# A change to a kernel

A Trainium2 kernel in raw Bass for eight cores. Each change is traced through the code before it is run; then its result is given, and at the end why.

## The inputs

From the reference program:

~~~python
kernel_name = 'mk_decoder_preln_d2_seqx_r2_6e9c13'
~~~

The reference program's inputs, by name, type and shape, before any split over the cores:

~~~text
x: float32 [8, 100, 512]
ctx_768: float32 [8, 722, 384]
L0_attn_time_decay: float32 [512]
L0_attn_time_first: float32 [512]
L0_attn_w_tk: float32 [512, 512]
L0_attn_w_tv: float32 [512, 512]
L0_attn_w_tr: float32 [512, 512]
L0_attn_w_ck: float32 [512, 2048]
L0_attn_w_cv: float32 [2048, 512]
L0_attn_w_cr: float32 [512, 512]
L0_attn_ln1_g: float32 [512]
L0_attn_ln1_b: float32 [512]
L0_attn_ln2_g: float32 [512]
L0_attn_ln2_b: float32 [512]
L0_attn_mix_k: float32 [1, 1, 512]
L0_attn_mix_v: float32 [1, 1, 512]
L0_attn_mix_r: float32 [1, 1, 512]
L0_attn_cmix_k: float32 [1, 1, 512]
L0_attn_cmix_r: float32 [1, 1, 512]
L0_xattn_Wq: float32 [512, 512]
L0_xattn_bq: float32 [512]
L0_xattn_Wk: float32 [384, 512]
L0_xattn_bk: float32 [512]
L0_xattn_Wv: float32 [384, 512]
L0_xattn_bv: float32 [512]
L0_xattn_Wo: float32 [512, 512]
L0_xattn_bo: float32 [512]
L0_ffn_centroids: float32 [8, 512]
L0_ffn_W1: float32 [8, 512, 2048]
L0_ffn_b1: float32 [8, 2048]
L0_ffn_W2: float32 [8, 2048, 512]
L0_ffn_b2: float32 [8, 512]
L1_attn_weight_q: float32 [512, 512]
L1_attn_weight_k: float32 [512, 512]
L1_attn_weight_v: float32 [512, 512]
L1_attn_theta: float32 [512]
L1_xattn_Wq: float32 [512, 1024]
L1_xattn_Wk: float32 [384, 1024]
L1_xattn_Wv: float32 [384, 1024]
L1_xattn_Wo: float32 [1024, 512]
L1_xattn_bo: float32 [512]
L1_ffn_qweights: int32 [6, 512, 512]
L1_ffn_scales: float32 [6, 512, 32]
L1_ffn_biases: float32 [6, 512]
L1_ffn_lora_a: float32 [6, 32, 512]
L1_ffn_lora_b: float32 [6, 512, 32]
L1_ffn_ln_gamma: float32 [3, 512]
L1_ffn_ln_beta: float32 [3, 512]
~~~

## The kernel

This version passes the check below. Parts that the changes do not touch are left out, as marked.

~~~python
from contextlib import ExitStack
import concourse.bass as bass
from concourse import mybir
from concourse.alu_op_type import AluOpType as ALU
F32, F32R, I32 = mybir.dt.float32, mybir.dt.float32r, mybir.dt.int32
ACT = mybir.ActivationFunctionType
AX = mybir.AxisListType
CORES = 8
P = 128
B, S, C = 8, 100, 512
KC = C // P
NKV, CKV = 722, 384
KX = CKV // P
KH = NKV // 2
KPARTS = (slice(0, KH + KH % 2), slice(KH + KH % 2, NKV))
# ... lines 16 to 22 left out
GROUP, RANK = 16, 32
EPS, NEG_INF, CLAMP = 1e-5, -1e38, 1e4
RING = 7
PAIRS = 3
# ... lines 27 to 43 left out
def stream():
    blocks = [("w", n) for n in ("w_tk", "w_tv", "w_tr")] + [("kv", "Wk")]
    mlp = [("w", ("L0", second, s)) for second, s in mlp_order(1)]
# ... lines 47 to 55 left out
STREAM = stream()
AT = {b: i for i, b in enumerate(STREAM)}
class Steps:
    def __init__(self, eng, sem):
        self.eng, self.sem, self.n = eng, sem, 0
    def __call__(self, ins):
        ins.then_inc(self.sem, 1)
        self.n += 1
    def settle(self):
        self.eng.wait_ge(self.sem, self.n)
class Core:
    def __init__(self, nc, ctx, d):
        self.nc, self.d, self.ctx = nc, d, ctx
        self.sems = {}
        self.ps = ctx.enter_context(nc.psum_tensor("ps", [P, 8, 512], F32))
        sb = lambda n, shape, dt=F32: ctx.enter_context(nc.sbuf_tensor(n, shape, dt))
        self.sb = sb
# ... lines 73 to 91 left out
        self.load = [self.sem(f"block_load{i}") for i in range(RING)]
# ... lines 93 to 98 left out
        self.free = {}
    def shared(self, *all_wanted):
        sets = []
        for wanted in all_wanted:
# ... lines 103 to 107 left out
    def sem(self, name):
        if name not in self.sems:
            self.sems[name] = self.ctx.enter_context(self.nc.semaphore(name))
        return self.sems[name]
    def col(self, name, i=0, n=1):
        return self.par[:, COL[name] + i:COL[name] + i + n]
    def slot(self, b):
        return self.ring[:, b % RING]
    def wait_block(self, eng, b):
        eng.wait_ge(self.load[b % RING], self.loads[b])
    def load_block(self, sp, b):
        if b >= RING:
            sp.wait_ge(*self.free[b - RING])
        kind, what = STREAM[b]
        sem, d = self.load[b % RING], self.d
        if kind == "w":
            sp.dma_start(self.slot(b), d["w"][d["w_at"][what]].rearrange("p (k n) -> p k n", n=C)).then_inc(sem, 16)
        elif kind == "kv":
            sp.dma_start(self.slot(b)[:, 0:KX], d["kv"][d["kv_at"][what]].rearrange("p (k n) -> p k n", n=C)).then_inc(sem, 16)
        elif kind == "q":
            sp.dma_start(self.slot(b).bitcast(I32), d["qw"][what].rearrange("p (k n) -> p k n", n=C)).then_inc(sem, 16)
        else:
            n = P // GROUP
            for k in range(KC):
                part = d["scales"][what, n * k:n * k + n, :].unsqueeze(1).to_broadcast([n, GROUP, C])
                sp.dma_start(self.slot(b)[:, k], part).then_inc(sem, 16)
def spread(cols, n=S):
    return cols.unsqueeze(2).to_broadcast([cols.shape[0], cols.shape[1], n])
def norm(m, dve, own, src, dst, eps=EPS):
# ... lines 137 to 141 left out
    dve.tensor_scalar(m.mv[:, 1:2], m.mv[:, 1:2], eps, None, ALU.add).then_inc(m.sem("norm_var"), 1)
# ... lines 143 to 147 left out
def keep_warm(m, pe, bank, n):
    for _ in range(n):
        pe.matmul(m.ps[:, bank, 0:P], m.ident[:, :], m.ident[:, :], start=True, stop=True)
def to_channels(m, pe, src, bank, chunks=KC):
# ... lines 152 to 154 left out
def turned(m, bank, chunks=KC):
    return m.ps[:, bank, 0:chunks * S].rearrange("p (k s) -> p k s", s=S)
def linear_channels(m, pe, b, src, bank):
    m.wait_block(pe, b)
    for c in range(KC):
        for k in range(KC):
            last = pe.matmul(m.ps[:, bank, c * S:(c + 1) * S], m.slot(b)[:, k, c * P:(c + 1) * P], src[:, k, :],
                             start=k == 0, stop=k == KC - 1)
    return last
def linear_tokens(m, pe, b, src, bank, start=True, stop=True):
    m.wait_block(pe, b)
# ... lines 166 to 190 stand in the diff
        pe.wait_ge(m.sem("tm_ry"), 1)
# ... lines 192 to 202 stand in the diff
        act.wait_ge(m.sem("wkv_diff"), 1)
        act.activation(self.t[:, :, :, :], self.t[:, :, :, :], ACT.Exp).then_inc(m.sem("wkv_exp"), 1)
        act.wait_ge(m.sem("tm_mm"), 2)
        act.activation(self.v[:, :, :], turned(m, 1), ACT.Copy).then_inc(m.sem("tm_v"), 1)
        beside(1)
        act.wait_ge(m.sem("wkv_diff"), 2)
        act.activation(self.qq[:, :, :], self.qq[:, :, :], ACT.Ln).then_inc(m.sem("wkv_exp"), 1)
        beside(2)
# ... lines 211 to 213 left out
        act.activation(self.r[:, :, :], turned(m, 2), ACT.Exp, scale=-1.0).then_inc(m.sem("tm_v"), 1)
# ... lines 215 to 217 left out
        beside(4)
    def vector(self, dve, own):
        m = self.m
        own(dve.memset(self.h[:, :, 0:1], 0.0))
        own(dve.memset(self.mx[:, :, 0:1], NEG_INF))
        own(dve.memset(self.qq[:, :, 0:1], 1.0))
        own(dve.memset(self.aa[:, :, 0:1], 0.0))
        dve.wait_ge(m.sem("x_load"), 16)
        own(norm(m, dve, own, m.x[:, :], m.u[:, :]))
# ... lines 227 to 248 stand in the diff
        own.settle()
        for c in range(KC):
            own(dve.tensor_tensor_scan(mx[:, c, 1:], k_[:, c, :], m.col("time_decay", c).to_broadcast([P, S]), NEG_INF,
                                       ALU.max, ALU.add))
        own.settle()
        own(dve.tensor_tensor(top[:, :, :], mx[:, :, 0:S], k_[:, :, :], ALU.max))
        own.settle()
        own(dve.tensor_tensor(t[:, 0], mx[:, :, 0:S], top[:, :, :], ALU.subtract))
        own(dve.tensor_tensor(t[:, 1], k_[:, :, :], top[:, :, :], ALU.subtract))
# ... lines 258 to 294 left out
        own.settle()
        own(dve.reciprocal(top[:, :, :], top[:, :, :]))
        own(dve.tensor_tensor(f[:, 0], f[:, 0], f[:, 1], ALU.add))
        own.settle()
        dve.wait_ge(m.sem("tm_mm"), 3)
        dve.tensor_tensor(self.a[:, 0], f[:, 0], top[:, :, :], ALU.mult).then_inc(m.sem("tm_ry"), 1)
        dve.wait_ge(m.sem("tm_back"), 1)
        own(dve.tensor_tensor(m.u[:, :], m.ps[0:S, 3, :], m.u[:, :], ALU.add))
# ... lines 303 to 324 stand in the diff
    def high(self, act, i, part=slice(0, KC)):
# ... lines 326 to 344 stand in the diff
                                 stop=stop and k == KC - 1 and b == 1)
        return last
    def tensor(self, pe, beside):
        m, n = self.m, self.n
        for s in range(-2, n + self.lag - 2):
            if s + 2 < n:
                t = s + 2
                if t >= 2:
                    pe.wait_ge(self.sem("evac"), t - 1)
                self.product(pe, self.A_BANK + t % 2, m.xp, self.index[0, t], True, True).then_inc(self.sem("a_mm"), 1)
            if 0 <= s + 1 < n:
                t = s + 1
                pe.wait_ge(self.sem("evac"), t + 1)
                if t >= 2:
                    pe.wait_ge(self.sem("hb"), t - 1)
                to_channels(m, pe, self.hs[:, t % 2], self.T_BANK + t % 2).then_inc(self.sem("turn"), 1)
            beside(s)
            b = s - self.lag + 2
            if b >= 0:
                e, j = divmod(b, NJ)
                pe.wait_ge(self.sem("h_low"), b + 1)
                if j == 0 and e >= 2:
# ... lines 367 to 411 stand in the diff
        done = PAIRS
        def bias(t):
            dve.wait_ge(self.sem("turn"), t + 1)
            if t >= 2:
# ... lines 416 to 442 stand in the diff
            if s != 1 and done < blocks:
                self.low(dve, done)
                done += 1
            if s != 0 and t < n:
                bias(t)
            if s >= 0 and done < blocks:
# ... lines 449 to 455 stand in the diff
        finish(self.experts - 1)
    def gpsimd(self, pool, own, beside):
        for t in range(self.n):
            if t in self.fast:
                continue
            pool.wait_ge(self.sem("hg"), t + 1)
            if t >= 2:
                pool.wait_ge(self.sem("b_mm"), t - 1)
            own(pool.tensor_copy(self.hp[:, t % 2, 0], self.hg[:, t % 2]))
            own.settle()
            pool.tensor_tensor(self.hp[:, t % 2, 1], self.hg[:, t % 2], self.hp[:, t % 2, 0].bitcast(F32),
                               ALU.subtract).then_inc(self.sem("h_low"), 1)
            beside(t)
def split_tokens_scalar(m, act, src, ready, name):
    act.wait_ge(*ready)
    act.activation(m.xp[:, 0], src, ACT.Copy).then_inc(m.sem(f"{name}_x_high"), 1)
# ... lines 472 to 483 stand in the diff
        m.free[self.cr] = (m.sem("cm_cr"), 1)
    def tensor(self, pe, ahead):
        m = self.m
        pe.wait_ge(m.sem("cm_norm"), 1)
        to_channels(m, pe, m.xn, 3).then_inc(m.sem("cm_turn"), 1)
        ahead(pe)
# ... lines 490 to 511 stand in the diff
            act.activation(self.gate, m.ps[0:S, self.GATE_BANK, :], ACT.Exp, scale=-1.0).then_inc(m.sem("cm_exp"), 1)
        self.mlp.scalar(act, gate)
# ... lines 514 to 540 stand in the diff
            own(dve.reciprocal(self.gate, self.gate))
            own.settle()
        def finish(e):
            dve.wait_ge(m.sem("L0_b_mm"), NJ)
            own(dve.tensor_tensor(self.t[:, :], m.ps[0:S, WideMLP.Y_BANK, :], self.gate, ALU.mult))
            own.settle()
            own(dve.tensor_tensor(m.x[:, :], m.x[:, :], self.t[:, :], ALU.add))
            own.settle()
        self.mlp.vector(dve, finish, gate)
class KeysValues:
    def __init__(self, m, name, D, wk, wv, kt, vv, bias, banks, high=None):
        self.banks, self.highs = banks, high
        self.m, self.name, self.D, self.kt, self.vv, self.bias = m, name, D, kt, vv, bias
        self.w = wk + wv
        KG = 2 * KC
        self.groups = [("k", i, i, g) for i in range(len(wk)) for g in range(KG)]
        self.keys = len(self.groups)
        self.groups += [("v", i, len(wk) + i, r) for i in range(len(wv)) for r in range(KVC)]
        self.done = [max(g + 1 for g, group in enumerate(self.groups) if group[2] == b) for b in range(len(self.w))]
        for b, block in enumerate(self.w):
            m.free[block] = (m.sem(f"{name}_kv_mm"), self.done[b])
# ... lines 562 to 565 left out
    def high(self, act, b):
        m = self.m
        m.wait_block(act, self.w[b])
        if b >= 2:
            act.wait_ge(m.sem(f"{self.name}_kv_mm"), self.done[b - 2])
        act.activation(self.highs[:, b % 2], m.slot(self.w[b])[:, 0:KX], ACT.Copy).then_inc(m.sem(f"{self.name}_w_high"), 1)
    def low(self, dve, b):
        m = self.m
        dve.wait_ge(m.sem(f"{self.name}_w_high"), b + 1)
        dve.tensor_tensor(m.ring_low[:, self.w[b] % RING, 0:KX], m.slot(self.w[b])[:, 0:KX], self.highs[:, b % 2].bitcast(F32),
                          ALU.subtract).then_inc(m.sem(f"{self.name}_w_low"), 1)
    def tensor(self, pe, lo, hi):
# ... lines 578 to 582 left out
        for g in range(lo, hi):
            what, i, b, j = self.groups[g]
# ... lines 585 to 587 left out
            bank = self.banks[g % n]
# ... lines 589 to 598 left out
            for k in range(KX):
                for pw, pc in passes:
                    first, final = k == 0 and (pw, pc) == passes[0], k == KX - 1 and (pw, pc) == passes[-1]
                    if what == "k":
                        n, c = divmod(j, KC)
                        part = KPARTS[n]
# ... lines 605 to 610 left out
    def scalar(self, act, lo, hi):
        m = self.m
        for g in range(lo, hi):
            what, i, _, j = self.groups[g]
            act.wait_ge(m.sem(f"{self.name}_kv_mm"), g + 1)
            bank = self.banks[g % len(self.banks)]
            if what == "k":
                n, c = divmod(j, KC)
                part = KPARTS[n]
                to, of = self.kt[:, i * KC + c, part], m.ps[:, bank, 0:part.stop - part.start]
                if self.bias:
                    ins = act.activation(to, of, ACT.Identity, bias=m.col("bk", c))
                else:
                    ins = act.activation(to, of, ACT.Copy)
            else:
                if g == self.keys:
                    act.wait_ge(m.sem(f"{self.name}_pad"), 1)
                hs, n = C // self.D, self.rows(j)
                ins = act.activation(self.vv[0:n, j, i * hs:(i + 1) * hs, :],
                                     m.ps[0:n, bank, :].rearrange("p (h d) -> p h d", d=self.D), ACT.Copy)
            ins.then_inc(m.sem(f"{self.name}_kv"), 1)
    def vector_pad(self, dve):
        dve.memset(self.vv[:, KVC - 1], 0.0).then_inc(self.m.sem(f"{self.name}_pad"), 1)
class Attention:
    S_BANK, T_BANK, O_BANK = 0, 4, 6
    LAG_T, LAG_O = 3, 4
    def __init__(self, m, name, D, kv, clip, pick):
        self.m, self.name, self.D, self.kv, self.clip, self.pick = m, name, D, kv, clip, pick
        self.parts = H * D // C
    def sem(self, n):
        return self.m.sem(f"{self.name}_{n}")
# ... lines 642 to 648 left out
    def tensor(self, pe, fill):
# ... lines 650 to 660 left out
        def turn(h):
# ... lines 662 to 669 left out
            last.then_inc(self.sem("turn"), 1)
# ... lines 671 to 677 left out
        pe.wait_ge(self.sem("kv"), self.kv.keys)
        for i in range(H + self.LAG_O):
# ... lines 680 to 683 left out
            if i == self.LAG_T:
                pe.wait_ge(self.sem("kv"), len(self.kv.groups))
# ... lines 686 to 688 left out
            if i == H + self.LAG_O - 1:
# ... lines 690 to 693 left out
                pe.transpose(m.ps[0:H, self.T_BANK, 0:S], m.rec[:, :], m.ident[0:S, 0:S]).then_inc(self.sem("rec_turn"), 1)
# ... lines 695 to 703 left out
    def scalar(self, act, extra=None):
        m = self.m
        def evac(h):
            act.wait_ge(self.sem("turn"), h + 1)
            if h >= 2:
                act.wait_ge(self.sem("o_mm"), h - 1)
            act.activation(m.pt[:, h % 2].rearrange("p (n k) s -> p n (k s)", n=2),
                           m.ps[:, self.turn_bank(h):self.turn_bank(h) + 2, 0:3 * S], ACT.Copy).then_inc(self.sem("pt"), 1)
# ... lines 712 to 717 left out
                    act.wait_ge(self.sem("turn"), i - PROBS + 1)
# ... lines 719 to 729 left out
            act.activation(m.spread[:, i * KC:(i + 1) * KC], turned(m, self.S_BANK + i), ACT.Copy).then_inc(self.sem("spread"), 1)
    def vector(self, dve, own, extra=None):
# ... lines 732 to 748 left out
        def evac(h):
            dve.wait_ge(self.sem("turn"), h + 1)
            if h >= 2:
                dve.wait_ge(self.sem("o_mm"), h - 1)
            dve.tensor_copy(m.pt[:, h % 2].rearrange("p (n k) s -> p n (k s)", n=2),
                            m.ps[:, self.turn_bank(h):self.turn_bank(h) + 2, 0:3 * S]).then_inc(self.sem("pt"), 1)
# ... lines 755 to 769 left out
        for i in range(self.parts):
            dve.wait_ge(self.sem("spread"), i + 1)
            part = slice(i * KC, (i + 1) * KC)
            ins = dve.tensor_tensor(m.ot[:, part], turned(m, self.O_BANK + i), m.spread[:, part], ALU.mult)
            if self.clip:
                own(ins)
                own.settle()
                ins = dve.tensor_tensor(m.ot[:, part], m.ot[:, part], spread(m.col("bv", 0, KC)), ALU.add)
            ins.then_inc(self.sem("ot"), 1)
class CrossAttention:
    def __init__(self, m, name, D, wq, wo, kv, biases, pick):
        self.m, self.name, self.D, self.wq, self.wo, self.biases = m, name, D, wq, wo, biases
        self.core = Attention(m, name, D, kv, biases, pick)
        self.parts = len(wq)
        for i in range(self.parts):
            m.free[wq[i]] = (self.sem("q_mm"), i + 1)
            m.free[wo[i]] = (self.sem("out_mm"), i + 1)
    def sem(self, n):
        return self.m.sem(f"{self.name}_{n}")
# ... lines 789 to 795 left out
            pe.wait_ge(self.sem("kv"), self.core.kv.last_use(Attention.O_BANK + i))
# ... lines 797 to 802 left out
    def scalar(self, act, fill, extra):
        m = self.m
        act.wait_ge(self.sem("x_turn"), 1)
        act.activation(m.xt[:, :, :], turned(m, 3), ACT.Copy).then_inc(self.sem("xt"), 1)
        fill()
        self.core.scalar(act, extra)
    def vector(self, dve, own, extra=None):
# ... lines 810 to 827 left out
class Experts:
    def __init__(self, m, sb, mlp):
        self.m, self.mlp = m, mlp
        self.cen = sb("cen", [P, KC, E])
        self.b2 = sb("b2", [E, C])
        self.before = sb("before", [S, E, E])
        self.sc, self.rank = (sb(n, [S, E]) for n in ("gate_sc", "gate_rank"))
        self.cmp, self.eq = (sb(n, [S, E, E]) for n in ("gate_cmp", "gate_eq"))
        self.den = sb("gate_den", [S, 1])
        self.gt = sb("gate_t", [E, S])
# ... lines 838 to 841 left out
        sp.dma_start(self.before[:, :, :], m.d["before"]).then_inc(m.sem("gate_load"), 16)
# ... lines 843 to 861 left out
    def scalar(self, act):
        m = self.m
        split_tokens_scalar(m, act, turned(m, 3), (m.sem("moe_x_turn"), 1), "moe")
        act.activation(m.xt[:, :, :], turned(m, 3), ACT.Copy).then_inc(m.sem("moe_xt"), 1)
        act.wait_ge(m.sem("gate_mm"), 1)
        act.activation(self.sc[:, :], m.ps[0:S, 7, 0:E], ACT.Exp, scale=-1.0).then_inc(m.sem("gate_exp"), 1)
        act.wait_ge(m.sem("a_exp"), H)
        act.activation(m.nmax[:, 0], m.low_clamp[:, :], ACT.Gelu)
        self.mlp.scalar(act)
    def gpsimd(self, pool, own, beside):
        self.mlp.gpsimd(pool, own, beside)
    def gpsimd_ahead(self, pool):
        for i in range(PAIRS):
            self.mlp.low(pool, i)
    def vector(self, dve, own, at_end):
# ... lines 877 to 881 left out
        def step(ins):
# ... lines 883 to 907 left out
        def finish(e):
            if e == E - 1:
                at_end()
            dve.wait_ge(m.sem("moe_b_mm"), NJ * (e + 1))
            if e > 0:
                dve.wait_ge(m.sem("moe_y"), e)
            dve.scalar_tensor_tensor(m.x[:, :], m.ps[0:S, WideMLP.Y_BANK + e % 2, :], rank[:, e:e + 1], m.x[:, :],
                                     ALU.mult, ALU.add).then_inc(m.sem("moe_y"), 1)
        self.mlp.vector(dve, finish, biases)
        dve.wait_ge(m.sem("moe_y"), E)
class Retention:
    def __init__(self, m, sb, q, k):
        self.m, self.q, self.k = m, q, k
        self.theta = sb("theta", [P, KC])
        self.decay = sb("decay", [S, S])
        self.st = sb("ret_s", [S, S])
        self.blocks = [AT["w", n] for n in ("rq", "rk", "rv")]
        for i, b in enumerate(self.blocks):
            m.free[b] = (m.sem("ret_mm"), i + 1)
    def sync(self, sp):
        sp.dma_start(self.decay[:, :], self.m.d["decay"]).then_inc(self.m.sem("decay_load"), 16)
    def tensor(self, pe, between):
# ... lines 930 to 937 left out
        linear_tokens(m, pe, self.blocks[2], m.xt, 2).then_inc(m.sem("ret_mm"), 1)
# ... lines 939 to 948 left out
    def scalar(self, act, between):
        m = self.m
        act.activation(self.theta[:, :], m.col("theta", 0, KC), ACT.Exp, scale=0.0).then_inc(m.sem("ret_theta"), 1)
        between(0)
        act.wait_ge(m.sem("ret_turn"), 1)
        act.activation(m.xt[:, :, :], turned(m, 3), ACT.Copy).then_inc(m.sem("ret_xt"), 1)
        between(1)
        act.wait_ge(m.sem("ret_mm"), 3)
        act.activation(m.o[:, 0:C], m.ps[0:S, 2, :], ACT.Copy).then_inc(m.sem("ret_v"), 1)
    def vector(self, dve, own, after_norm):
# ... lines 959 to 962 left out
        for i, to in enumerate((self.q, self.k)):
            dve.wait_ge(m.sem("ret_mm"), i + 1)
            dve.tensor_tensor(to[:, :, :], turned(m, i), spread(self.theta[:, :]), ALU.mult).then_inc(m.sem("ret_qk"), 1)
        dve.wait_ge(m.sem("decay_load"), 16)
        dve.wait_ge(m.sem("ret_s_mm"), 1)
        dve.tensor_tensor(self.st[:, :], m.ps[0:S, 3, 0:S], self.decay[:, :], ALU.mult).then_inc(m.sem("ret_s"), 1)
# ... lines 969 to 971 left out
class Quantised:
    HALF = 7.5
    Y_BANK, Z_BANK, T_BANK, WARM_BANK = 0, 2, 3, 7
    def __init__(self, m, la, lb, z):
        self.m, self.la, self.lb, self.z = m, la, lb, z
        self.q = [AT["q", i] for i in range(LAYERS)]
        self.s = [AT["scale", i] for i in range(LAYERS)]
        for i in range(LAYERS):
            m.free[self.q[i]] = (m.sem("f_mm"), i + 1)
            m.free[self.s[i]] = (m.sem("f_weight"), i + 1)
    def sync(self, sp):
        m = self.m
        sp.wait_ge(m.sem("a_out_mm"), 1)
        sp.wait_ge(m.sem("moe_b_mm"), E * NJ)
        sp.dma_start(self.la[:, :, :, :], m.d["lora_a"]).then_inc(m.sem("lora_load"), 16)
        sp.dma_start(self.lb[:, :, :], m.d["lora_b"]).then_inc(m.sem("lora_load"), 16)
    def weight(self, dve, i, part=slice(0, KC)):
# ... lines 989 to 993 left out
        ins = dve.scalar_tensor_tensor(q, q.bitcast(I32), 7.5, m.slot(self.s[i])[:, part], ALU.subtract, ALU.mult)
        if part.stop == KC:
            ins.then_inc(m.sem("f_weight"), 1)
    def tensor(self, pe):
        m = self.m
        pe.wait_ge(m.sem("lora_load"), 32)
        for i in range(LAYERS):
            even, bank = i % 2 == 0, self.Y_BANK + i % 2
            if even:
# ... lines 1003 to 1005 left out
                to_channels(m, pe, m.xn if i == 0 else m.u, self.T_BANK).then_inc(m.sem("f_turn"), 1)
                keep_warm(m, pe, self.WARM_BANK, 3)
                pe.wait_ge(m.sem("f_xt"), i // 2 + 1)
            else:
                keep_warm(m, pe, self.WARM_BANK, 10)
                pe.wait_ge(m.sem("f_norm"), i // 2 + 1)
                to_channels(m, pe, m.xn, self.T_BANK).then_inc(m.sem("f_turn"), 1)
# ... lines 1013 to 1025 left out
            pe.matmul(m.ps[0:S, bank, :], self.z[:, :], self.lb[:, i, :], start=False, stop=True).then_inc(m.sem("f_mm"), 1)
    def scalar(self, act):
        m = self.m
        for i in range(LAYERS):
            act.wait_ge(m.sem("f_turn"), i + 1)
            if i % 2 == 0:
                act.activation(m.xt[:, :, :], turned(m, self.T_BANK), ACT.Copy).then_inc(m.sem("f_xt"), 1)
            else:
                for k in range(KC):
                    g = (i // 2) * KC + k
                    act.activation(m.xt[:, k, :], m.ps[:, self.T_BANK, k * S:(k + 1) * S], ACT.Gelu, scale=m.col("gamma", g),
                                   bias=m.col("beta", g)).then_inc(m.sem("f_gelu"), 1)
            act.wait_ge(m.sem("f_z_mm"), i + 1)
            act.activation(self.z[0:RANK, :], m.ps[0:RANK, self.Z_BANK, 0:S], ACT.Copy).then_inc(m.sem("f_z"), 1)
    def vector(self, dve, own):
# ... lines 1041 to 1044 left out
        dve.tensor_scalar(self.lb[:, :, :], self.lb[:, :, :], self.HALF, None, ALU.mult).then_inc(m.sem("f_lora"), 1)
# ... lines 1046 to 1048 left out
        for i in range(LAYERS):
            bank = m.ps[0:S, self.Y_BANK + i % 2, :]
# ... lines 1051 to 1053 left out
            if i % 2 == 0:
                norm(m, dve, own, bank, m.xn[:, :], EPS * self.HALF ** 2).then_inc(m.sem("f_norm"), 1)
# ... lines 1056 to 1058 left out
            elif i < LAYERS - 1:
                dve.scalar_tensor_tensor(m.u[:, :], bank, 1 / self.HALF, m.u[:, :], ALU.mult, ALU.add).then_inc(m.sem("f_h"), 1)
                dve.wait_ge(m.sem("f_h"), i // 2 + 2)
            else:
                dve.scalar_tensor_tensor(m.x[:, :], bank, 1 / self.HALF, m.x[:, :], ALU.mult, ALU.add).then_inc(m.sem("f_out"), 1)
def build(nc, d):
    with ExitStack() as ctx:
        m = Core(nc, ctx, d)
        sb = m.sb
        (pairs,), (kt1, vv1) = m.shared([("pairs", [P, PAIRS, 2, KC, C], F32R)],
                                      [("kt1", [P, 2 * KC, NKV], F32), ("vv1", [P, KVC, H, 64], F32)])
# ... lines 1070 to 1075 left out
        mixes, (m.ot, m.qh), (m.o, ret_q, ret_k) = m.shared(
            [(n, [P, 3, KC, S], F32) for n in ("tm_a", "tm_b")],
            [("ot", [P, 2 * KC, S], F32), ("qh", [P, H, S], F32)],
            [("o", [S, C], F32), ("ret_q", [P, KC, S], F32), ("ret_k", [P, KC, S], F32)])
        hidden, (kv_high, la) = m.shared([("hs", [S, 2, C], F32), ("hb", [P, 2, KC, S], F32), ("hg", [P, 2, KC, S], F32),
                                       ("hp", [P, 2, 2, KC, S], F32R)],
                                      [("kv_high", [P, 2, KX, C], F32R), ("la", [P, LAYERS, KC, RANK], F32)])
        m.spread = m.qh
# ... lines 1084 to 1090 stand in the diff
        ret = Retention(m, sb, ret_q, ret_k)
        kv1 = KeysValues(m, "b", 64, [AT["kv", f"xWk{i}"] for i in range(2)], [AT["kv", f"xWv{i}"] for i in range(2)], kt1, vv1, False, (6, 7, 4, 5), kv_high)
        x1 = CrossAttention(m, "b", 64, [AT["w", f"xWq{i}"] for i in range(2)], [AT["w", f"xWo{i}"] for i in range(2)], kv1, False, pick)
        ffn = Quantised(m, la, lb, z)
        HALVES = slice(0, KC // 2), slice(KC // 2, KC)
        N0, N1 = len(kv0.groups), len(kv1.groups)
        CUTS = (0, 3, 4, 6, 8, N1 - 4)
        def heads_load(sp, i):
            sp.dma_start(m.bo_row[:, :], d["bo"][i:i + 1].to_broadcast([S, C])).then_inc(m.sem(f"bo_load{i}"), 16)
            sp.dma_start(pick[:, 0:(i + 1) * KC], d[f"pick{i}"]).then_inc(m.sem(f"pick_load{i}"), 16)
        with nc.Block() as block:
            @block.sync
            def _(sp):
# ... lines 1104 to 1117 stand in the diff
                after = AT["kv", "xWv1"]
                for b in range(RING, len(STREAM)):
                    m.load_block(sp, b)
                    if b == after:
                        sp.wait_ge(m.sem("a_out_mm"), 1)
                        heads_load(sp, 1)
                        ffn.sync(sp)
                sp.wait_ge(m.sem("f_out"), 1)
                sp.dma_start(d["out"], m.x[:, :]).then_inc(m.sem("store"), 16)
# ... lines 1127 to 1136 stand in the diff
                keep_warm(m, pe, 7, 12)
                moe.tensor(pe)
                pe.wait_ge(m.sem("moe_y"), E - 1)
                ret.tensor(pe, lambda pe, i: kv1.tensor(pe, CUTS[i], CUTS[i + 1]))
                x1.tensor(pe, lambda i: kv1.tensor(pe, *((N1 - 4, N1 - 2), (N1 - 2, N1))[i]))
                keep_warm(m, pe, ffn.WARM_BANK, 12)
                ffn.tensor(pe)
# ... lines 1144 to 1159 stand in the diff
                    if 4 <= i < 4 + 4 * PAIRS and i % 4 < 2:
                        moe.mlp.high(act, i // 4 - 1, HALVES[i % 2])
                tm.scalar(act, beside_scans)
                cmix.scalar(act, lambda: kv0.scalar(act, 9, 11))
                kv0.scalar(act, 11, N0 - 1)
# ... lines 1165 to 1176 left out
                kv1.high(act, 3)
                kv1.scalar(act, kv1.done[1], N1 - 4)
                x1.scalar(act, lambda: kv1.scalar(act, N1 - 4, N1 - 2), lambda i: kv1.scalar(act, N1 - 2, N1) if i == 1 else None)
                ffn.scalar(act)
            @block.gpsimd
            def _(pool):
                own = Steps(pool, m.sem("pool_own"))
                pool.memset(m.power[:, :], -0.5).then_inc(m.sem("power"), 1)
# ... lines 1185 to 1194 stand in the diff
                moe.gpsimd_ahead(pool)
                inverse_deviation(m, pool, 5)
                def split_context(t):
                    k, low = divmod(t - 4, 2)
                    if not 0 <= k < KX:
                        return
                    if low:
                        own.settle()
# ... lines 1203 to 1233 left out
def kernel(**inputs):
# ... lines 1235 to 1242 left out
    L0, X0, F0, R1, X1, F1 = "L0_attn_", "L0_xattn_", "L0_ffn_", "L1_attn_", "L1_xattn_", "L1_ffn_"
# ... lines 1244 to 1250 left out
    for i in range(2):
        part = slice(i * C, (i + 1) * C)
        named |= {f"x{n}{i}": a[X1 + n][:, part] for n in ("Wq", "Wk", "Wv")} | {f"xWo{i}": a[X1 + "Wo"][part]}
    def block(what):
# ... lines 1255 to 1258 left out
        part = slice(j * C, (j + 1) * C)
        first, last = (a[L0 + "w_ck"], a[L0 + "w_cv"]) if name == "L0" else (a[F0 + "W1"][e], a[F0 + "W2"][e])
# ... lines 1261 to 1284 left out
    own = [{"x": np.ascontiguousarray(a["x"][c]),
            "ctx": np.ascontiguousarray(a["ctx_768"][c].reshape(NKV, KX, P).transpose(2, 1, 0))} for c in range(CORES)]
# ... lines 1287 to 1294 left out
~~~

## The check

Each version is built for the chip and then run in the instruction-level simulator with its race detector on. The run must end, and the outputs must be finite and agree with the reference within bounds. A version can fail by a data race, a semaphore race, a deadlock, NaN or inf, wrong values, a read of memory that it has not written, or a refusal by the build. The simulator fills memory that was never written with NaN and refuses most reads of bytes that still belong to an earlier tile. The race detector takes semaphore waits and drains, with what follows from them, as order. Queue order serves between TensorE's matmuls and transposes, except in the row-tile case below; on another engine it does not order a compute instruction's write after an earlier compute instruction's read, whatever the distance. It also counts as data races, when nothing orders them, two engines on one PSUM bank and 32-partition quadrant, reads included; two matmuls from different row tiles of one tiling mode into one bank and quadrant; and two Pool instructions in which different Q7 cores both read or both write the same 16 partitions, the cores being counted from each operand's start partition. A wait on an engine's compute instruction covers its earlier compute instructions. Most reads of SBUF or PSUM bytes last written under another tensor's name are refused, padding included.

## Change 1, to the kernel above

~~~diff
--- before.py
+++ after.py
@@ -166,25 +166,31 @@
     for k in range(KC):
         last = pe.matmul(m.ps[0:S, bank, :], src[:, k, :], m.slot(b)[:, k, :], start=start and k == 0, stop=stop and k == KC - 1)
     return last
+def mix_tokens(m, dve, own, h, step, wanted, done):
+    own.settle()
+    own(dve.tensor_tensor(step, h[:, :, 1:], h[:, :, 0:S], ALU.subtract))
+    own.settle()
+    for to, mix in wanted:
+        for k in range(KC):
+            dve.scalar_tensor_tensor(to[:, k], step[:, k], m.col(mix, k), h[:, k, 0:S], ALU.mult, ALU.add).then_inc(m.sem(done), 1)
 class TimeMix:
     def __init__(self, m, sb, mixes, state):
         self.m = m
         self.h = sb("tm_h", [P, KC, S + 1])
-        self.keep = sb("tm_keep", [P, 3, KC])
         self.a, self.b = mixes
         self.k, self.v, self.r, self.mx, self.qq, self.aa, self.t, self.f, self.top = state
         self.blocks = [AT["w", n] for n in ("w_tk", "w_tv", "w_tr")]
         for i, b in enumerate(self.blocks):
             m.free[b] = (m.sem("tm_mm"), i + 1)
-    def tensor(self, pe, beside):
+    def tensor(self, pe):
         m = self.m
         pe.wait_ge(m.sem("const_load"), 16)
         keep_warm(m, pe, 7, 8)
         pe.wait_ge(m.sem("tm_norm"), 1)
         to_channels(m, pe, m.xn, 3).then_inc(m.sem("tm_turn"), 1)
-        beside()
+        keep_warm(m, pe, 7, 12)
         for i, b in enumerate(self.blocks):
-            pe.wait_ge(m.sem("tm_mixed"), i + 1)
+            pe.wait_ge(m.sem("tm_mixed"), KC * (i + 1))
             linear_channels(m, pe, b, self.a[:, i], i).then_inc(m.sem("tm_mm"), 1)
     def tensor_back(self, pe):
         m = self.m
@@ -192,11 +198,6 @@
         for k in range(KC):
             last = pe.transpose(m.ps[0:S, 3, k * P:(k + 1) * P], self.a[:, 0, k, :], m.ident[:, :])
         last.then_inc(m.sem("tm_back"), 1)
-    def gpsimd(self, pool):
-        m = self.m
-        pool.wait_ge(m.sem("tm_h"), 1)
-        for i in range(3):
-            pool.tensor_tensor(self.b[:, i], self.h[:, :, 0:S], spread(self.keep[:, i]), ALU.mult).then_inc(m.sem("tm_old"), 1)
     def scalar(self, act, beside):
         m = self.m
         beside(0)
@@ -227,22 +228,12 @@
         own.settle()
         norm(m, dve, own, m.u[:, :], m.xn[:, :]).then_inc(m.sem("tm_norm"), 1)
         dve.wait_ge(m.sem("param_load"), 16)
-        own(dve.tensor_scalar(self.keep[:, :, :], m.col("mix_k", 0, 3 * KC).rearrange("p (i k) -> p i k", k=KC), -1.0, 1.0,
-                              ALU.mult, ALU.add))
         dve.wait_ge(m.sem("tm_turn"), 1)
         for k in range(KC):
-            ins = dve.tensor_scalar(self.h[:, k, 1:], m.ps[:, 3, k * S:(k + 1) * S], m.col("ln1_g", k), m.col("ln1_b", k),
-                                    ALU.mult, ALU.add)
-            if k < KC - 1:
-                own(ins)
-        own.settle()
-        ins.then_inc(m.sem("tm_h"), 1)
-        dve.wait_ge(m.sem("tm_h"), 1)
-        for i, n in enumerate(("mix_k", "mix_v", "mix_r")):
-            own(dve.tensor_tensor(self.a[:, i], self.h[:, :, 1:], spread(m.col(n, 0, KC)), ALU.mult))
-            own.settle()
-            dve.wait_ge(m.sem("tm_old"), i + 1)
-            dve.tensor_tensor(self.a[:, i], self.a[:, i], self.b[:, i], ALU.add).then_inc(m.sem("tm_mixed"), 1)
+            own(dve.tensor_scalar(self.h[:, k, 1:], m.ps[:, 3, k * S:(k + 1) * S], m.col("ln1_g", k), m.col("ln1_b", k),
+                                  ALU.mult, ALU.add))
+        mix_tokens(m, dve, own, self.h, self.b[:, 0], [(self.a[:, i], n) for i, n in enumerate(("mix_k", "mix_v", "mix_r"))],
+                   "tm_mixed")
         k_, t, f, mx, qq, aa, top = self.k, self.t, self.f, self.mx, self.qq, self.aa, self.top
         dve.wait_ge(m.sem("tm_mm"), 1)
         own(dve.tensor_copy(k_[:, :, :], turned(m, 0)))
@@ -303,22 +294,27 @@
         own.settle()
 class WideMLP:
     A_BANK, T_BANK, Y_BANK = 0, 2, 4
-    def __init__(self, m, name, experts, pairs, bufs, relu):
-        self.m, self.name, self.experts, self.pairs, self.relu = m, name, experts, pairs, relu
+    def __init__(self, m, name, experts, pairs, bufs, relu, plain=None):
+        self.m, self.name, self.experts, self.pairs, self.relu, self.plain = m, name, experts, pairs, relu, plain
         self.n = experts * NJ
+        self.whole = 2 if relu else 0
         self.fast = list(range(self.n)) if relu else [0, self.n - 2, self.n - 1]
         self.lag = 2 if relu else 3
-        self.early, self.late = ((-1, 1), (0,)) if relu else ((), ())
         self.order = mlp_order(experts)
         self.index = {o: i for i, o in enumerate(self.order)}
         self.raw = [AT["w", (name, second, s)] for second, s in self.order]
         self.hs, self.hb, self.hg, self.hp = bufs
         for i, b in enumerate(self.raw):
-            m.free[b] = (self.sem(f"w_low{i % PAIRS}"), i // PAIRS + 1)
+            m.free[b] = (self.sem("a_mm"), i + 1) if i < self.whole else self.split(i)
     def sem(self, n):
         return self.m.sem(f"{self.name}_{n}")
     def hidden(self, t):
         return (self.hb if self.relu else self.hg)[:, t % 2]
+    def split(self, i, what="low"):
+        n, at = divmod(i - self.whole, PAIRS)
+        return self.sem(f"w_{what}{at}"), n + 1
+    def pair(self, i):
+        return self.pairs[:, (i - self.whole) % PAIRS]
     def used(self, i):
         second, s = self.order[i]
         return (self.sem("b_mm") if second else self.sem("a_mm")), s + 1
@@ -326,19 +322,23 @@
         m = self.m
         if part.start == 0:
             m.wait_block(act, self.raw[i])
-            if i >= PAIRS:
+            if i >= PAIRS + self.whole:
                 act.wait_ge(*self.used(i - PAIRS))
-        ins = act.activation(self.pairs[:, i % PAIRS, 0, part], m.slot(self.raw[i])[:, part], ACT.Copy)
+        ins = act.activation(self.pair(i)[:, 0, part], m.slot(self.raw[i])[:, part], ACT.Copy)
         if part.stop == KC:
-            ins.then_inc(self.sem(f"w_high{i % PAIRS}"), 1)
+            ins.then_inc(self.split(i, "high")[0], 1)
     def low(self, eng, i):
         m = self.m
-        eng.wait_ge(self.sem(f"w_high{i % PAIRS}"), i // PAIRS + 1)
-        eng.tensor_tensor(self.pairs[:, i % PAIRS, 1], m.slot(self.raw[i]), self.pairs[:, i % PAIRS, 0].bitcast(F32),
-                          ALU.subtract).then_inc(self.sem(f"w_low{i % PAIRS}"), 1)
+        eng.wait_ge(*self.split(i, "high"))
+        eng.tensor_tensor(self.pair(i)[:, 1], m.slot(self.raw[i]), self.pair(i)[:, 0].bitcast(F32),
+                          ALU.subtract).then_inc(self.split(i)[0], 1)
     def product(self, pe, bank, src, i, start, stop):
-        pe.wait_ge(self.sem(f"w_low{i % PAIRS}"), i // PAIRS + 1)
-        w = self.pairs[:, i % PAIRS]
+        if i < self.whole:
+            return linear_tokens(self.m, pe, self.raw[i], self.plain, bank, start, stop)
+        if i == self.whole:
+            pe.wait_ge(self.m.sem(f"{self.name}_x_low"), 1)
+        pe.wait_ge(*self.split(i))
+        w = self.pair(i)
         for k in range(KC):
             for a, b in ((0, 0), (1, 0), (0, 1)):
                 last = pe.matmul(self.m.ps[0:S, bank, :], src[:, a, k, :], w[:, b, k, :], start=start and k == 0 and a == b,
@@ -367,45 +367,49 @@
                     pe.wait_ge(self.sem("y"), e - 1)
                 self.product(pe, self.Y_BANK + e % 2, self.hp[:, b % 2], self.index[1, b], j == 0, j == NJ - 1
                              ).then_inc(self.sem("b_mm"), 1)
-    def scalar(self, act, between=None):
-        m, n = self.m, self.n
+    def evac(self, act, t):
+        m = self.m
+        act.wait_ge(self.sem("a_mm"), t + 1)
+        if t >= 2:
+            act.wait_ge(self.sem("turn"), t - 1)
+        act.activation(self.hs[:, t % 2], m.ps[0:S, self.A_BANK + t % 2, :], ACT.Relu if self.relu else ACT.Copy
+                       ).then_inc(self.sem("evac"), 1)
+    def activate(self, act, t):
+        m = self.m
+        if t >= 2:
+            act.wait_ge(self.sem("h_low"), t - 1)
+        if self.relu:
+            act.wait_ge(self.sem("turn"), t + 1)
+            act.activation(self.hb[:, t % 2], turned(m, self.T_BANK + t % 2), ACT.Square).then_inc(self.sem("hb"), 1)
+        else:
+            act.wait_ge(self.sem("hb"), t + 1)
+            act.activation(self.hg[:, t % 2], self.hb[:, t % 2], ACT.Gelu).then_inc(self.sem("hg"), 1)
+        if t in self.fast:
+            if t >= 2:
+                act.wait_ge(self.sem("b_mm"), t - 1)
+            act.wait_ge(self.sem("hb" if self.relu else "hg"), t + 1)
+            act.activation(self.hp[:, t % 2, 0], self.hidden(t), ACT.Copy).then_inc(self.sem("h_high"), 1)
+    def split_vector(self, dve, t):
+        dve.wait_ge(self.sem("h_high"), self.fast.index(t) + 1)
+        if t > 0:
+            dve.wait_ge(self.sem("h_low"), t)
+        dve.tensor_tensor(self.hp[:, t % 2, 1], self.hidden(t), self.hp[:, t % 2, 0].bitcast(F32),
+                          ALU.subtract).then_inc(self.sem("h_low"), 1)
+    def scalar(self, act):
+        n = self.n
         blocks = len(self.order)
         done = PAIRS
-        def evac(t):
-            act.wait_ge(self.sem("a_mm"), t + 1)
-            if t >= 2:
-                act.wait_ge(self.sem("turn"), t - 1)
-            act.activation(self.hs[:, t % 2], m.ps[0:S, self.A_BANK + t % 2, :], ACT.Relu if self.relu else ACT.Copy).then_inc(self.sem("evac"), 1)
-        def activate(t):
-            if t >= 2:
-                act.wait_ge(self.sem("h_low"), t - 1)
-            if self.relu:
-                act.wait_ge(self.sem("turn"), t + 1)
-                act.activation(self.hb[:, t % 2], turned(m, self.T_BANK + t % 2), ACT.Square).then_inc(self.sem("hb"), 1)
-            else:
-                act.wait_ge(self.sem("hb"), t + 1)
-                act.activation(self.hg[:, t % 2], self.hb[:, t % 2], ACT.Gelu).then_inc(self.sem("hg"), 1)
-            if t in self.fast:
-                if t >= 2:
-                    act.wait_ge(self.sem("b_mm"), t - 1)
-                act.wait_ge(self.sem("hb" if self.relu else "hg"), t + 1)
-                act.activation(self.hp[:, t % 2, 0], self.hidden(t), ACT.Copy).then_inc(self.sem("h_high"), 1)
         for s in range(-2, n):
-            if s >= -1 and s not in self.late and (self.relu or s != 1) and done < blocks:
+            if s >= -1 and s != 1 and done < blocks:
                 self.high(act, done)
                 done += 1
             if s + 2 < n:
-                evac(s + 2)
-            if s >= 0 and s not in self.early and done < blocks:
+                self.evac(act, s + 2)
+            if s >= 0 and done < blocks:
                 self.high(act, done)
                 done += 1
             if 0 <= s + 1 < n:
-                activate(s + 1)
-            if s in self.early and done < blocks:
-                self.high(act, done)
-                done += 1
-            if s == -1 and between:
-                between()
+                self.activate(act, s + 1)
     def vector(self, dve, finish, beside):
         m, n = self.m, self.n
         blocks = len(self.order)
@@ -416,27 +420,7 @@
                 dve.wait_ge(self.sem("hg"), t - 1)
             dve.tensor_tensor(self.hb[:, t % 2], turned(m, self.T_BANK + t % 2), spread(m.col("b1", t * KC, KC)),
                               ALU.add).then_inc(self.sem("hb"), 1)
-        def split(t):
-            dve.wait_ge(self.sem("h_high"), self.fast.index(t) + 1)
-            if t > 0:
-                dve.wait_ge(self.sem("h_low"), t)
-            dve.tensor_tensor(self.hp[:, t % 2, 1], self.hidden(t), self.hp[:, t % 2, 0].bitcast(F32),
-                              ALU.subtract).then_inc(self.sem("h_low"), 1)
-        for s in range(-2, n if self.relu else -2):
-            t = s + 1
-            if s >= -1 and s not in self.late and done < blocks:
-                self.low(dve, done)
-                done += 1
-            if s in self.late and done < blocks:
-                self.low(dve, done)
-                done += 1
-            if t in self.fast:
-                split(t)
-            if (s >= 0 and s not in self.late or s in self.early) and done < blocks:
-                self.low(dve, done)
-                done += 1
-            beside(s)
-        for s in range(-1, -1 if self.relu else n):
+        for s in range(-1, n):
             t = s + 1
             if s == 0:
                 bias(t)
@@ -449,7 +433,7 @@
                 self.low(dve, done)
                 done += 1
             if t in self.fast:
-                split(t)
+                self.split_vector(dve, t)
             beside(s)
             if s > NJ and s % NJ == 1:
                 finish(s // NJ - 1)
@@ -472,12 +456,40 @@
 def split_tokens_vector(m, dve, src, name):
     dve.wait_ge(m.sem(f"{name}_x_high"), 1)
     dve.tensor_tensor(m.xp[:, 1], src, m.xp[:, 0].bitcast(F32), ALU.subtract).then_inc(m.sem(f"{name}_x_low"), 1)
+class NarrowMLP(WideMLP):
+    AHEAD = (2, 3)
+    def scalar(self, act, gate):
+        self.evac(act, 0)
+        self.high(act, 4)
+        self.evac(act, 1)
+        self.activate(act, 0)
+        gate()
+        self.evac(act, 2)
+        self.high(act, 5)
+        self.activate(act, 1)
+        self.high(act, 6)
+        self.evac(act, 3)
+        self.activate(act, 2)
+        self.high(act, 7)
+        self.activate(act, 3)
+    def vector(self, dve, finish, gate):
+        self.low(dve, 2)
+        self.low(dve, 3)
+        self.low(dve, 4)
+        self.split_vector(dve, 0)
+        gate()
+        self.low(dve, 5)
+        self.split_vector(dve, 1)
+        self.low(dve, 6)
+        self.split_vector(dve, 2)
+        self.low(dve, 7)
+        self.split_vector(dve, 3)
+        finish(0)
 class ChannelMix:
     GATE_BANK = 5
     def __init__(self, m, sb, tm, mlp):
         self.m, self.mlp = m, mlp
         self.h, self.a, self.b = tm.h, tm.a, tm.b
-        self.keep = sb("cm_keep", [P, 2, KC])
         self.gate = m.o[:, 0:C]
         self.t = m.xn
         self.cr = AT["w", "w_cr"]
@@ -490,22 +502,13 @@
         def gate(s):
             if s != -1:
                 return
-            pe.wait_ge(m.sem("cm_mixed"), 2)
+            pe.wait_ge(m.sem("cm_mixed"), 2 * KC)
             linear_tokens(m, pe, self.cr, self.a[:, 2], self.GATE_BANK).then_inc(m.sem("cm_cr"), 1)
-        pe.wait_ge(m.sem("L0_x_low"), 1)
+        pe.wait_ge(m.sem("cm_mixed"), KC)
         self.mlp.tensor(pe, gate)
-    def gpsimd_ahead(self, pool):
-        for i in range(PAIRS - 1):
-            self.mlp.low(pool, i)
-    def gpsimd(self, pool):
-        m = self.m
-        pool.wait_ge(m.sem("cm_h"), 1)
-        for i in range(2):
-            pool.tensor_tensor(self.b[:, 1 + i], self.h[:, :, 0:S], spread(self.keep[:, i]), ALU.mult).then_inc(m.sem("cm_old"), 1)
-        self.mlp.low(pool, PAIRS - 1)
     def scalar(self, act, ahead):
         m = self.m
-        split_tokens_scalar(m, act, self.a[:, 1], (m.sem("cm_mixed"), 1), "L0")
+        split_tokens_scalar(m, act, self.a[:, 1], (m.sem("cm_mixed"), KC), "L0")
         ahead()
         def gate():
             act.wait_ge(m.sem("cm_cr"), 1)
@@ -514,27 +517,15 @@
     def vector(self, dve, own):
         m = self.m
         norm(m, dve, own, m.u[:, :], m.xn[:, :]).then_inc(m.sem("cm_norm"), 1)
-        own(dve.tensor_scalar(self.keep[:, :, :], m.col("cmix_k", 0, 2 * KC).rearrange("p (i k) -> p i k", k=KC), -1.0, 1.0,
-                              ALU.mult, ALU.add))
         own(dve.tensor_tensor(m.x[:, :], m.x[:, :], m.u[:, :], ALU.add))
         dve.wait_ge(m.sem("cm_turn"), 1)
         for k in range(KC):
-            ins = dve.tensor_scalar(self.h[:, k, 1:], m.ps[:, 3, k * S:(k + 1) * S], m.col("ln2_g", k), m.col("ln2_b", k),
-                                    ALU.mult, ALU.add)
-            if k < KC - 1:
-                own(ins)
-        own.settle()
-        ins.then_inc(m.sem("cm_h"), 1)
-        dve.wait_ge(m.sem("cm_h"), 1)
-        for i, n in enumerate(("cmix_k", "cmix_r")):
-            own(dve.tensor_tensor(self.a[:, 1 + i], self.h[:, :, 1:], spread(m.col(n, 0, KC)), ALU.mult))
-            own.settle()
-            dve.wait_ge(m.sem("cm_old"), i + 1)
-            dve.tensor_tensor(self.a[:, 1 + i], self.a[:, 1 + i], self.b[:, 1 + i], ALU.add).then_inc(m.sem("cm_mixed"), 1)
+            own(dve.tensor_scalar(self.h[:, k, 1:], m.ps[:, 3, k * S:(k + 1) * S], m.col("ln2_g", k), m.col("ln2_b", k),
+                                  ALU.mult, ALU.add))
+        mix_tokens(m, dve, own, self.h, self.b[:, 0], [(self.a[:, 1 + i], n) for i, n in enumerate(("cmix_k", "cmix_r"))],
+                   "cm_mixed")
         split_tokens_vector(m, dve, self.a[:, 1], "L0")
-        def gate(s):
-            if s != -1:
-                return
+        def gate():
             dve.wait_ge(m.sem("cm_exp"), 1)
             own(dve.tensor_scalar(self.gate, self.gate, 1.0, None, ALU.add))
             own.settle()
@@ -1084,7 +1075,7 @@
         pick = sb("pick", [H, 2 * KC, P])
         z = sb("z", [RANK + 1, S])
         tm = TimeMix(m, sb, mixes, state)
-        cmix = ChannelMix(m, sb, tm, WideMLP(m, "L0", 1, pairs, hidden, True))
+        cmix = ChannelMix(m, sb, tm, NarrowMLP(m, "L0", 1, pairs, hidden, True, mixes[0][:, 1]))
         kv0 = KeysValues(m, "a", 32, [AT["kv", "Wk"]], [AT["kv", "Wv"]], kt0, vv0, True, (6, 5, 7))
         x0 = CrossAttention(m, "a", 32, [AT["w", "Wq"]], [AT["w", "Wo"]], kv0, True, pick)
         moe = Experts(m, sb, WideMLP(m, "moe", E, pairs, hidden, False))
@@ -1104,14 +1095,14 @@
                 sp.dma_start(m.x[:, :], d["x"]).then_inc(m.sem("x_load"), 16)
                 sp.dma_start(m.ident[:, :], d["ident"]).then_inc(m.sem("const_load"), 16)
                 sp.dma_start(m.par[:, :], d["params"]).then_inc(m.sem("param_load"), 16)
+                m.load_block(sp, AT["w", "w_tk"])
+                m.load_block(sp, AT["w", "w_tv"])
                 sp.dma_start(m.ctx_t[:, :, KPARTS[0]], d["ctx"][:, :, KPARTS[0]]).then_inc(m.sem("ctx_load0"), 16)
-                first = AT["kv", "Wk"]
-                m.load_block(sp, first)
-                m.load_block(sp, AT["w", "w_tk"])
+                m.load_block(sp, AT["kv", "Wk"])
+                m.load_block(sp, AT["w", "w_tr"])
                 sp.dma_start(m.ctx_t[:, :, KPARTS[1]], d["ctx"][:, :, KPARTS[1]]).then_inc(m.sem("ctx_load1"), 16)
-                for b in range(RING):
-                    if b not in (first, AT["w", "w_tk"]):
-                        m.load_block(sp, b)
+                for b in range(AT["kv", "Wk"] + 1, RING):
+                    m.load_block(sp, b)
                 heads_load(sp, 0)
                 moe.sync(sp)
                 ret.sync(sp)
@@ -1127,10 +1118,10 @@
                 sp.wait_ge(m.sem("store"), 16)
             @block.tensor
             def _(pe):
-                tm.tensor(pe, lambda: kv0.tensor(pe, 0, 2))
-                kv0.tensor(pe, 2, 8)
+                tm.tensor(pe)
+                kv0.tensor(pe, 0, 7)
                 tm.tensor_back(pe)
-                kv0.tensor(pe, 8, 9)
+                kv0.tensor(pe, 7, 9)
                 cmix.tensor(pe, lambda pe: kv0.tensor(pe, 9, 11))
                 kv0.tensor(pe, 11, N0 - 1)
                 x0.tensor(pe, lambda i: kv0.tensor(pe, *((N0 - 1, N0 - 1), (N0 - 1, N0))[i]))
@@ -1144,16 +1135,14 @@
             @block.scalar
             def _(act):
                 def beside_scans(i):
-                    if i == 0:
-                        kv0.scalar(act, 0, 2)
-                    if i == 2:
-                        cmix.mlp.high(act, 0)
+                    if i == 3:
+                        kv0.scalar(act, 0, 1)
                     if i == 4:
-                        kv0.scalar(act, 2, 4)
-                        cmix.mlp.high(act, 1)
-                        kv0.scalar(act, 4, 8)
+                        kv0.scalar(act, 1, 3)
                         cmix.mlp.high(act, 2)
-                        kv0.scalar(act, 8, 9)
+                        kv0.scalar(act, 3, 5)
+                        cmix.mlp.high(act, 3)
+                        kv0.scalar(act, 5, 9)
                 def beside_heads(i):
                     if i == 1:
                         kv0.scalar(act, N0 - 1, N0)
@@ -1185,10 +1174,7 @@
                 pool.wait_ge(m.sem("power"), 1)
                 inverse_deviation(m, pool, 1)
                 inverse_deviation(m, pool, 2)
-                tm.gpsimd(pool)
-                cmix.gpsimd_ahead(pool)
                 inverse_deviation(m, pool, 3)
-                cmix.gpsimd(pool)
                 pool.wait_ge(m.sem("tm_back"), 1)
                 pool.memset(m.pr[:, :, NKV:], 0.0).then_inc(m.sem("probs_pad"), 1)
                 inverse_deviation(m, pool, 4)
~~~

### Trace

1. The diff in order.
 - `mix_tokens` is new: DVE, step in `b[:, 0]`, KC increments of the done semaphore per mix.
 - `TimeMix` loses `tm_keep`, its Pool part, `tm_h` and `tm_old`; `tm_mixed` now counts to 12.
 - `WideMLP` gains `plain`, `whole`, `split`, `pair`. With relu, blocks 0 and 1 go raw through `linear_tokens`; `x_low` is waited on in `product` at `i == self.whole`.
 - `evac`, `activate` and `split_vector` become methods; the moe loops are simplified.
 - `NarrowMLP` unrolls L0 on ACT and DVE.
 - `ChannelMix` loses its Pool part; PE waits `cm_mixed` at KC and 2*KC in place of `L0_x_low` at 1.
 - In `build`: `mixes[0][:, 1]` is passed as `plain`, the load order changes, kv0 groups are cut 0-7, 7-9, and the ACT side work moves.

2. `mix_tokens`: are values and order kept? It forms h_old + mix*(h_new - h_old), the same as h_new*mix + h_old*(1-mix). The opening `own.settle()` covers the h writes and column 0; a second settle covers `step`. Operands are `step[:, k]` [P,S], a [P,1] column and `h[:, k, 0:S]`, which is a legal scalar_tensor_tensor. Readers wait 4, 8, 12 on `tm_mixed`. DVE is the only incrementer.

3. Reuse of h, a and b[:, 0] by ChannelMix: the stt reads carry `tm_mixed` and DVE does not wait on that itself. PE waits `KC * (i + 1)` before `tm_mm`, and DVE waits `tm_mm` at 3 before `tm_ry`. That chain closes the write-after-read.

4. Does the L0 index arithmetic work? i=2,3,4 use pair slots 0,1,2 at count 1; i=5,6,7 use the same slots at count 2. `high` waits `used(i - 3)` from i=5. The `mlp_order` lines are left out; PE's own trips consume A0, A1, A2, B0, A3, B1, B2, B3, which fits `whole = 2` and `m.free` = (`a_mm`, i+1).

5. Deadlock trial of L0. PE: A0 (`cm_mixed` 4), A1, turn 0 (`evac` 1), gate matmul (`cm_mixed` 8), A2 (`x_low`, `w_low0` 1), turn 1, B0 (`h_low` 1, `w_low1` 1), A3 (`w_low2` 1), turn 2 (`evac` 3, `hb` 1), B1 (`w_low0` 2), turn 3, B2, B3.
 ACT: evac 0, high 4, evac 1, activate 0, gate, evac 2 (`a_mm` 3), high 5 (`a_mm` 3), activate 1, high 6 (`b_mm` 1), evac 3, activate 2, high 7 (`a_mm` 4), activate 3.
 DVE: low 2, 3, 4, split 0, gate, low 5, split 1, low 6, split 2, low 7, split 3, finish. Every wait finds its producer earlier, so there is no cycle here.

6. hp, hb, hs: `activate(2)` waits `h_low` 1 and `b_mm` 1; `evac(2)` waits `turn` 1. `h_low` 1 follows `h_high` 1, which also orders ACT's own read of hb[0] before the rewrite.

7. kv0 reorder: three banks (6, 5, 7). On the supposition that group g waits for the evacuation of g-3, groups 3 to 6 need kv counts 1 to 4. ACT gives 1 at `beside(3)` and the rest in `beside(4)`; groups 3 and 4 are evacuated before `high(act, 3)` waits for its block. DVE reaches `tm_ry` without PE's back transposes. No stall appears. Gate bank 5 holds kv0 group 10 earlier; ACT drains it before `evac(0)`, and PE waits `evac` 1 before the gate matmul.

8. moe: `whole` is 0, so the slots and counts are the old ones; the loop conditions reduce to the old non-relu ones. The extra `moe_x_low` wait at i=0 names the semaphore that `split_tokens_vector` increments for "moe"; that call is on left-out lines.

9. The removed wait `pe.wait_ge(m.sem("L0_x_low"), 1)` also ordered something else. Which? `self.gate = m.o[:, 0:C]`, and `m.o` comes from the same `m.shared` call as `tm_a`: the sets are alternatives over one space. `tm_a` is [P,3,KC,S], 4800 bytes per partition; `a[:, 1]` occupies 1600 to 3200. `o` is [S,C], 2048 bytes, first in its set as `tm_a` is first in its own. Laid from a common start, `o` covers 0 to 2048, hence bytes 1600 to 2048 of `a[:, 1]` on partitions 0 to 99. Laid downwards from a common end, it covers 2752 to 4800 of `tm_a` and still overlaps `a[:, 1]`. The lines of `shared` are left out; the first-in-set order supports the overlap both ways.

10. Who reads `a[:, 1]`, and is each read before ACT's write of the gate, `act.activation(self.gate, ..., ACT.Exp, scale=-1.0)`?
 - PE's A0 and A1 stand before the gate matmul; the Trainium skill's TensorE page states that matmuls complete in program order, and ACT waits `cm_cr`. Ordered.
 - ACT's own copy to `xp[:, 0]` increments `L0_x_high`; ACT does not wait on that before the gate.
 - DVE's `split_tokens_vector(m, dve, self.a[:, 1], "L0")` reads `a[:, 1]` as `src` and increments `L0_x_low`. It stands after both mixes, so `cm_mixed` 8 does not cover it.

11. Is there any other path from that DVE read to the gate write? ACT's waits up to the gate are `cm_mixed` 4, kv0's `kv_mm`, `a_mm` 1 and 2, the load of raw block 4, `turn` 1 and `cm_cr` 1. PE's waits before `cm_cr` are `cm_mixed` 4 and 8, block loads and `evac` 1. `x_low` and `w_low0` are first waited on in A2, at s=0; the gate matmul sits in `beside(-1)`, one trip before. The load of raw 4 waits for the block seven places back, and later DVE releases (`w_low0` and on) belong to raw 2 and later; raw 2 to raw 4 would have to be at least seven apart, which the stream, partly left out, makes unlikely. `h_low` is waited on only from t=2. No path is found.

12. Before the change PE waited `L0_x_low` ahead of the whole MLP, so `cm_cr` implied that both split reads were done. Now the DVE read and the ACT write of the same bytes are unordered. Timing would usually put the read first, so values may well stay right, but no semaphore says so.

13. Weighing: index arithmetic, semaphores, banks and progress hold. The gate write over `a[:, 1]` has lost its order against DVE's split read, and a detector that counts only waits and drains meets it in every schedule. ACT's own `x_high` read before its gate write has the same gap. The reservation is the unseen `shared` layout and stream. The forecast is a data race at the gate's Exp.

Verdict before the run: it fails with a data race (chance of passing: 27 in 100).

### Result

The version failed with a data race.

~~~text
RaceCondition: Single-core race (core 0)
WRITE(o) without proper synchronization with prior op READ(tm_a) which is DVE instruction #87, but this WRITE is only synchronized with DVE instructions through #86.
Prior Instruction I-4070 : DVE TensorTensor wait:S[L0_x_high]>=1 out=[dt.float32r@xp_set+400:[[800, 128], [1, 400]]] in=[dt.float32@tm_a_set+400:[[1200, 128], [1, 400]], dt.float32@xp_set:[[800, 128], [1, 400]]] op=AluOpType.subtract  update:S[L0_x_low]++1
Current Instruction I-3046 : ACT Activation wait:S[cm_cr]>=1 out=[dt.float32@o_set:[[512, 100], [1, 512]]] in=[dt.float32@ps_set+2560:[[4096, 100], [1, 512]], 0, -1, 0] func=ActivationFunctionType.Exp  update:S[cm_exp]++1
~~~

## Trying a fix

Steps 9 to 13 found this fault. DVE I-4070, updating `L0_x_low`, is the `tm_a` read; ACT I-3046, waiting `cm_cr`, writes `o`. The Exp must wait `L0_x_low` at 1, which also covers ACT's earlier `L0_x_high` read, while PE keeps its early start.

~~~diff
--- before.py
+++ after.py
@@ -512,4 +512,5 @@
         ahead()
         def gate():
+            act.wait_ge(m.sem("L0_x_low"), 1)
             act.wait_ge(m.sem("cm_cr"), 1)
             act.activation(self.gate, m.ps[0:S, self.GATE_BANK, :], ACT.Exp, scale=-1.0).then_inc(m.sem("cm_exp"), 1)
~~~

The new wait holds the gate write until DVE has read `a[:, 1]`; DVE itself waited `L0_x_high`, so ACT's copy is done too. DVE reaches the split after both mixes and needs nothing from the gate, so no cycle arises. `L0_x_low` is incremented once, so count 1 fits. The remaining risk is a second race in the reordered loads, banks or shared spaces that this first report hid; the traced chains make that less likely than a pass. Chance of passing: 83 in 100.

The patched version passed the check.

The run confirms that the added wait orders the gate's Exp after DVE's split read; the patched version was not run on a chip. The patch cures the fault and keeps the change. It gives up only the Exp's overlap with that read. "The Exp must wait" is too strong: a wait on `L0_x_low` in PE's `gate`, ahead of `linear_tokens`, would order the pair through `cm_cr` and would still leave A0 and A1 early.

## Why change 1 failed

Engines synchronize only through semaphores, by the Trainium skill's architecture page, and the check takes semaphore waits and drains, with what follows from them, as order. Before the change PE ran `pe.wait_ge(m.sem("L0_x_low"), 1)` ahead of the MLP, so the gate matmul's increment implied the split read. On a chip nothing orders them in the failing version either: a late split read would take gate values into `xp[:, 1]`. Neither version was run on a chip.

The trace in hindsight. The forecast was right. Steps 9 to 11 decided it: the dropped wait, the overlap, then the search for another path from the DVE read to the gate write.

Step 13 contains a false statement: "ACT's own `x_high` read before its gate write has the same gap." That copy stands before `evac(0)` on ACT's queue, PE waits `evac` 1 ahead of the gate matmul, as step 7 says, and ACT waits `cm_cr` before the write. By the check a wait on an engine's compute instruction covers its earlier compute instructions, so ACT's own read was already ordered without a wait on `L0_x_high`. Step 11's list of ACT's waits up to the gate is incomplete: `activate(0)` also waits `hb` at 1. ACT's own Square makes that increment after the copy, so this wait orders the copy as well, but it says nothing of DVE's read. Step 11's remark that `h_low` is waited on only from t=2 holds for ACT alone: PE waits it for B0, but behind the gate matmul, so the search stands.

Step 7 rested on a supposition about left-out kv0 lines, step 9 on the unseen layout of `shared`, step 11 partly on the unseen stream. The first result settles the overlap, and the patched version's pass shows that no second fault was hidden from the check.

To carry over. When a change moves or drops a semaphore wait, list every later access that relied on it, including accesses through another name for the same shared bytes, and check that the remaining waits still order it after each earlier access that it conflicts with. Here that pair was an earlier read and a later write.
